# A change to a kernel

A Trainium2 kernel in raw Bass. Each change is traced through the code before it is run; then its result is given, and at the end why.

## The inputs

From the reference program:

~~~python
kernel_name = 'mk_gnn_resnorm_d1_gnn_r32_82b123'
~~~

The reference program's inputs, by name, type and shape:

~~~text
x: float32 [50000, 160]
src: int32 [50000]
dst: int32 [50000]
edge_attr_4: float32 [50000, 4]
edge_attr_8: float32 [50000, 8]
node_vec1: float32 [50000, 1]
L0_gnn_sc_w0: float32 [64, 64]
L0_gnn_sc_w1: float32 [32, 32]
L0_gnn_lin1_w0: float32 [64, 64]
L0_gnn_lin1_w1: float32 [32, 32]
L0_gnn_fc_w1: float32 [8, 64]
L0_gnn_fc_w2: float32 [64, 192]
L0_gnn_lin2_w0: float32 [96, 64]
L0_gnn_lin2_w1: float32 [96, 32]
L0_gnn_lin3_w: float32 [96, 1]
~~~

## The kernel

This version passes the check below. Parts that the changes do not touch are left out, as marked.

~~~python
import concourse.bass as bass
from concourse import mybir
from contextlib import ExitStack
import math
import numpy as np
P = 128
NS, NV, MU = 64, 96, 32
ROW = NS + NV
ROWA = ROW + 1
NW = 2 * NS + 2 * MU
EDGE_S = 8
OUTW = ROWA + MU
G = 4
SPARE = 8
RING = 48
X_RING = 48
GATHER_SEMS = 16
AHEAD = 60
TAIL = 10
HANDED = 2.0 ** -8
SLOTS = 4
CHUNK = 4
ROUNDS = 2
ZEROING = 3
BATCH = 7
LOADED = 3
STAGED = 4
Y_RING = 18
EPS = 1e-5
NEIGHBORS = 16.0
CONSTANTS = {
    "ident": (P, P), "weight": (P, 2 * P), "fc_w1": (2 * EDGE_S, 2 * NS), "fc_w2": (P, NW), "lin1_a": (P, ROW),
    "lin1_b": (NS, 2 * NS), "lin2_a": (P, NS + 1 + MU), "lin2_b": (P, OUTW), "sc_a": (P, ROW), "sc_b": (P, 2 * NS),
}
def batches_of(groups, first, last):
    sizes = first + [BATCH] * ((groups - sum(first) - sum(last)) // BATCH) + last
    starts = [sum(sizes[:b]) for b in range(len(sizes))]
    return list(zip(starts, sizes))
def wait(eng, sem, count):
    if count > 0:
        eng.wait_ge(sem, count)
def gnn_program(nc, xa, x_odd, x_last, src, dst, dst_rows, ea4, ea8t, constants, acc, out):
    fp32, i32 = mybir.dt.float32, mybir.dt.int32
    ALU, ACT = mybir.AluOpType, mybir.ActivationFunctionType
    NT = dst.shape[1]
    NPAIR = NT // 2
    NG = NT // G
    NODES = NT * P
    BATCHES = batches_of(NG, [2, BATCH - 2], [])
    NB = len(BATCHES)
    LOAD_OF = [(b, i) for b, (_, count) in enumerate(BATCHES) for i in range(count)]
    STATS = batches_of(NG, [], [4, BATCH - 4])
    NK = len(STATS)
    STAT_OF = [(k, i) for k, (_, count) in enumerate(STATS) for i in range(count)]
    REFINE = 10
    TAIL_FIRST, TAIL_MIDDLE = STATS[NK - 3][0], STATS[NK - 2][0]
    def after(k):
        g, count = STATS[k]
        return g + count
    def batch_rows(t, b):
        g, count = BATCHES[b]
        return t[g * G * P:(g + count) * G * P, :].rearrange("(p j) c -> p j c", p=P)
    ZEROS = acc.shape[0] // (SPARE * P)
    acc_z = acc.rearrange("(c p k) r -> c p (k r)", p=P, k=SPARE)
    with ExitStack() as ctx:
        def sb(name, shape, dt=fp32):
            return ctx.enter_context(nc.sbuf_tensor(name, shape, dt))
        def ps(name):
            return ctx.enter_context(nc.psum_tensor(name, [P, 512], fp32))
        def sem(name):
            return ctx.enter_context(nc.semaphore(name))
        constants_sb = sb("constants_sb", [P, constants.shape[1]])
        views, column = [], 0
        for rows, columns in CONSTANTS.values():
            views.append(constants_sb[0:rows, column:column + columns])
            column += columns
        ident_sb, weight_sb, fc_w1_sb, fc_w2_sb, lin1_a_sb, lin1_b_sb, lin2_a_sb, lin2_b_sb, sc_a_sb, sc_b_sb = views
        half_pi = sb("half_pi", [P, 1])
        back = sb("back", [P, 2])
        dst_f = sb("dst_f", [P, NT])
        spare_row = sb("spare_row", [P, NT], i32)
        to_spare = sb("to_spare", [P, NT])
        ea4_sb = sb("ea4_sb", [P, NT, 4])
        src_sb = sb("src_sb", [P, NT], i32)
        row_sb = sb("row_sb", [P, NT], i32)
        dst_i = row_sb
        is_last = sb("is_last", [P, NT])
        dstrow_sb = sb("dstrow_sb", [P, ROUNDS, 2 * CHUNK + 1, P], i32)
        CS_COLUMNS = LOADED * BATCH * G * ROWA
        shared = sb("shared", [P, CS_COLUMNS + Y_RING * G * ROW])
        cs_sb = shared[:, 0:CS_COLUMNS].rearrange("p (b j c) -> p b j c", b=LOADED, c=ROWA)
        y_sb = shared[:, CS_COLUMNS:CS_COLUMNS + Y_RING * G * ROW].rearrange("p (s j c) -> p s j c", s=Y_RING, c=ROW)
        at = 0
        def edge(columns):
            nonlocal at
            at += columns
            return shared[:, at - columns:at]
        comb_sb = edge(RING * 2 * ROWA).rearrange("p (s j c) -> p s j c", s=RING, j=2)
        feat_sb = edge(SLOTS * 2 * OUTW).rearrange("p (s j c) -> p s j c", s=SLOTS, j=2)
        xt_sb = edge(2 * 3 * P).rearrange("p (s c) -> p s c", s=2)
        h_sb = edge(2 * P).rearrange("p (s c) -> p s c", s=2)
# ... lines 102 to 113 left out
        XN_COLUMNS = LOADED * BATCH * G * ROWA
        x_shared = sb("x_shared", [P, XN_COLUMNS + LOADED * BATCH * G * (ROW - P)])
        xn_sb = x_shared[:, 0:XN_COLUMNS].rearrange("p (b j c) -> p b j c", b=LOADED, c=ROWA)
        xl_sb = x_shared[:, XN_COLUMNS:].rearrange("p (b c) -> p b c", b=LOADED)
        x_sb = x_shared[:, 0:X_RING * 2 * ROWA].rearrange("p (s c) -> p s c", s=X_RING)
        xnt_zeros = sb("xnt_zeros", [P, max(SPARE * ROWA, 2 * (G + 1) * P)])
        xnt_sb = xnt_zeros[:, 0:2 * (G + 1) * P].rearrange("p (s c) -> p s c", s=2)
        zeros = xnt_zeros[:, 0:SPARE * ROWA]
        NJ = BATCH * G
        angles = sb("angles", [P, 3, NJ])
# ... lines 124 to 133 left out
        var = sb("var", [P, 2, NJ])
        guess = sb("guess", [P, 2, NJ])
        fix = sb("fix", [P, NJ])
        fix2 = sb("fix2", [P, NJ])
        root = sb("root", [P, NJ])
        rstd_mean = sb("rstd_mean", [P, STAGED, 2, NJ])
        shift = sb("shift", [P, STAGED, NJ])
        XTZ, FPT, OC, W = (ctx.enter_context(nc.psum_tensor(n, [P, 2, 512], fp32)) for n in ("XTZ", "FPT", "OC", "W"))
        XT, Z, F, PT, OUT, COMB = XTZ[:, 0, :], XTZ[:, 1, :], FPT[:, 0, :], FPT[:, 1, :], OC[:, 0, :], OC[:, 1, :]
        xnt_banks = (XTZ, FPT)
        sc_banks = (W, OC)
        consts = sem("consts")
        idx_in = sem("idx_in")
        zeroed_tile = sem("zeroed_tile")
        acc_zeroed = [sem(f"acc_zeroed{s}") for s in range(ZEROING)]
        prep = sem("prep")
        weights_scaled = sem("weights_scaled")
        gathered = [sem(f"gathered{s}") for s in range(GATHER_SEMS)]
        src_in = sem("src_in")
        e8_in = [sem(f"e8_in{s}") for s in range(ROUNDS)]
        dstrow_in = [sem(f"dstrow_in{s}") for s in range(ROUNDS)]
        scattered = [sem(f"scattered{j}") for j in range(2)]
        xt_ready, z_ready, f_ready, w_ready = sem("xt_ready"), sem("z_ready"), sem("f_ready"), sem("w_ready")
        prodt_ready, out_ready, comb_ready = sem("prodt_ready"), sem("out_ready"), sem("comb_ready")
        h_done, xt_copied, f_copied, pt_copied = sem("h_done"), sem("xt_copied"), sem("f_copied"), sem("pt_copied")
        out_copied, comb_copied = sem("out_copied"), sem("comb_copied")
        q_done, prod_done, feat_done = sem("q_done"), sem("prod_done"), sem("feat_done")
        row_done = sem("row_done")
        tm_done, ts_done, vq_done, same_done, spare_done = (sem(n) for n in ("tm_done", "ts_done", "vq_done", "same_done", "spare_done"))
        last_done = sem("last_done")
        xn_in = [sem(f"xn_in{s}") for s in range(LOADED)]
        xl_in = [sem(f"xl_in{s}") for s in range(LOADED)]
        acc_in = [sem(f"acc_in{s}") for s in range(LOADED)]
        stored = [sem(f"stored{s}") for s in range(Y_RING)]
        xnt_ready, xnt_copied, sc_ready = sem("xnt_ready"), sem("xnt_copied"), sem("sc_ready")
        multiplied, angled, red_done, abs_done, trig_done, triga_done = (
            sem(n) for n in ("multiplied", "angled", "red_done", "abs_done", "trig_done", "triga_done"))
        times_sine, x_added, y_done, stats_done = sem("times_sine"), sem("x_added"), sem("y_done"), sem("stats_done")
        moments, guess_done, refined, mean_done, shift_done = (
            sem(n) for n in ("moments", "guess_done", "refined", "mean_done", "shift_done"))
        norm_done, norm_pool, norm_dve = sem("norm_done"), sem("norm_pool"), sem("norm_dve")
        chain = sem("chain")
        block = ctx.enter_context(nc.Block())
        @block.sync
        def _(sp):
            sp.dma_start(src_sb[:, :], src).then_inc(src_in, 16)
            sp.dma_start(constants_sb[:, :], constants).then_inc(consts, 16)
            sp.wait_ge(zeroed_tile, 1)
            for c in range(ZEROS):
                wait(sp, acc_zeroed[c % ZEROING], c // ZEROING * 16)
                sp.dma_start(acc_z[c, :, :], zeros[:, :]).then_inc(acc_zeroed[c % ZEROING], 16)
            for z in range(ZEROING):
                sp.wait_ge(acc_zeroed[z], 16 * len(range(z, ZEROS, ZEROING)))
            def load_x(b):
                g, count = BATCHES[b]
                if b >= LOADED:
                    over, groups = BATCHES[b - LOADED]
                    sp.wait_ge(x_added, over + groups)
                    sp.wait_ge(xnt_ready, over + groups)
                    sp.wait_ge(triga_done, b - LOADED + 1)
                sp.dma_start(xn_sb[:, b % LOADED, 0:count * G, :], batch_rows(xa, b)).then_inc(xn_in[b % LOADED], 16)
                sp.dma_start(xl_sb[:, b % LOADED, 0:count * P], batch_rows(x_last, b).rearrange("p j c -> p (j c)")
                             ).then_inc(xl_in[b % LOADED], 16)
            def load_acc(b):
                g, count = BATCHES[b]
                if b >= LOADED:
                    over, groups = BATCHES[b - LOADED]
                    sp.wait_ge(y_done, over + groups)
                sp.dma_start(cs_sb[:, b % LOADED, 0:count * G, :], batch_rows(acc, b)).then_inc(acc_in[b % LOADED], 16)
            def store(s):
                b = max(k for k in range(NB) if BATCHES[k][0] <= s)
                g, count = BATCHES[b]
                sp.wait_ge(norm_done, s + 1)
                if s >= TAIL_FIRST:
                    sp.wait_ge(norm_dve, s + 1 - TAIL_FIRST)
                if TAIL_FIRST <= s < TAIL_MIDDLE:
                    sp.wait_ge(norm_pool, s + 1 - TAIL_FIRST)
                sp.dma_start(batch_rows(out, b)[:, (s - g) * G:(s - g + 1) * G, :],
                             y_sb[:, s % Y_RING, :, :]).then_inc(stored[s % Y_RING], 16)
            sp.wait_ge(xt_ready, NPAIR)
            sp.wait_ge(q_done, NPAIR)
            for b in range(LOADED):
                load_x(b)
            for j in range(2):
                sp.wait_ge(scattered[j], 16 * NPAIR)
            for b in range(LOADED):
                load_acc(b)
            stores = 0
            for b in range(LOADED, NB):
                load_x(b)
                load_acc(b)
                g, count = BATCHES[b - 1]
                while stores < g - BATCH - 5:
                    store(stores)
                    stores += 1
            while stores < NG:
                store(stores)
                stores += 1
            for s in range(Y_RING):
                sp.wait_ge(stored[s], 16 * len(range(s, NG, Y_RING)))
        @block.gpsimd
        def _(pool):
            pool.memset(zeros[:, :], 0.0).then_inc(zeroed_tile, 1)
            pool.memset(half_pi[:, :], math.pi / 2).then_inc(prep, 1)
            pool.memset(back[:, :], 1.0 / HANDED).then_inc(prep, 1)
            pool.iota(spare_row[:, :], pattern=[[0, NPAIR], [P, 2]], base=NODES, channel_multiplier=1).then_inc(prep, 1)
            def gather(n):
                g, j = n // 2, n % 2
                sem_at, slot = g % GATHER_SEMS, g % X_RING
                if j == 0:
                    if g >= X_RING:
                        pool.wait_ge(xt_ready, g - X_RING + 1)
                        pool.wait_ge(q_done, g - X_RING + 1)
                    if g >= GATHER_SEMS:
                        pool.wait_ge(gathered[sem_at], g // GATHER_SEMS * 32)
                pool.indirect_dma_start(
                    out=x_sb[:, slot, j * ROWA:(j + 1) * ROWA], out_offset=None, in_=(xa, x_odd)[j],
                    in_offset=bass.IndirectOffsetOnAxis(ap=src_sb[:, n:n + 1], axis=0),
                ).then_inc(gathered[sem_at], 16)
            def scatter(t):
                k, j = t // 2, t % 2
                if j == 0:
                    pool.wait_ge(row_done, k + 1)
                pool.wait_ge(comb_copied, t + 1)
                if k > 0:
                    pool.wait_ge(scattered[j], 16 * k)
                pool.indirect_dma_start(
                    out=acc, out_offset=bass.IndirectOffsetOnAxis(ap=row_sb[:, t:t + 1], axis=0),
                    in_=comb_sb[:, k % RING, j, :], in_offset=None, compute_op=ALU.add,
                ).then_inc(scattered[j], 16)
            pool.wait_ge(src_in, 16)
            for n in range(2 * AHEAD):
                gather(n)
            for z in range(ZEROING):
                pool.wait_ge(acc_zeroed[z], 16 * len(range(z, ZEROS, ZEROING)))
            left, over = NT - 2 * AHEAD, NT - 2 * TAIL
            for t in range(NT):
                scatter(t)
                if t < over:
                    for n in range(t * left // over, (t + 1) * left // over):
                        gather(2 * AHEAD + n)
            def multiply_angle(b):
                g, count = BATCHES[b]
                n, slot = count * G, b % LOADED
                pool.wait_ge(acc_in[slot], (b // LOADED + 1) * 16)
                pool.wait_ge(xn_in[slot], (b // LOADED + 1) * 16)
                if b:
                    pool.wait_ge(red_done, b)
                pool.tensor_tensor(out=angles[:, 0, 0:n], in0=cs_sb[:, slot, 0:n, ROW], in1=xn_sb[:, slot, 0:n, 0],
                                   op=ALU.mult).then_inc(multiplied, 1)
            def scale_trig(b):
                n = BATCHES[b][1] * G
                pool.wait_ge(trig_done, b + 1)
                if b >= 2:
                    over, groups = BATCHES[b - 2]
                    pool.wait_ge(y_done, over + groups)
                    pool.wait_ge(times_sine, over + groups)
                attr = xn_sb[:, b % LOADED, 0:n, 0]
                for h in range(2):
                    last = pool.tensor_tensor(out=trig_a[:, b % 2, h, 0:n], in0=trig[:, b % 2, h, 0:n], in1=attr, op=ALU.mult)
                last.then_inc(triga_done, 1)
            def root_of(k):
                n, at = STATS[k][1] * G, k * REFINE
                v, w, t, u, y = var[:, k % 2, 0:n], guess[:, k % 2, 0:n], fix[:, 0:n], fix2[:, 0:n], root[:, 0:n]
                c = math.sqrt(ROW)
# ... lines 299 to 302 left out
                if k:
                    pool.wait_ge(refined, at)
                pool.tensor_tensor(out=t, in0=w, in1=w, op=ALU.mult).then_inc(refined, 1)
                yield
                pool.wait_ge(refined, at + 1)
                pool.tensor_tensor(out=t, in0=t, in1=v, op=ALU.mult).then_inc(refined, 1)
                yield
                pool.wait_ge(refined, at + 2)
                pool.tensor_scalar(u, t, 0.375, -1.25, ALU.mult, ALU.add).then_inc(refined, 1)
                yield
                pool.wait_ge(refined, at + 3)
                pool.tensor_tensor(out=t, in0=t, in1=u, op=ALU.mult).then_inc(refined, 1)
                yield
                pool.wait_ge(refined, at + 4)
                pool.tensor_scalar(u, t, 1.0, 1.875, ALU.mult, ALU.add).then_inc(refined, 1)
                yield
                pool.wait_ge(refined, at + 5)
                pool.tensor_tensor(out=y, in0=w, in1=u, op=ALU.mult).then_inc(refined, 1)
                yield
                pool.wait_ge(refined, at + 6)
                pool.tensor_tensor(out=t, in0=y, in1=y, op=ALU.mult).then_inc(refined, 1)
                yield
                pool.wait_ge(refined, at + 7)
                pool.tensor_tensor(out=t, in0=t, in1=v, op=ALU.mult).then_inc(refined, 1)
                yield
                pool.wait_ge(refined, at + 8)
                pool.tensor_scalar(u, t, -0.5 * c, 1.5 * c, ALU.mult, ALU.add).then_inc(refined, 1)
                yield
                pool.wait_ge(refined, at + 9)
                pool.tensor_tensor(out=rstd_mean[:, k % STAGED, 0, 0:n], in0=y, in1=u, op=ALU.mult).then_inc(refined, 1)
                yield
            def conv_times_sine(g):
                b, i = LOAD_OF[g]
                rows = slice(i * G, (i + 1) * G)
                if i == 0:
                    pool.wait_ge(triga_done, b + 1)
                cs = cs_sb[:, b % LOADED, rows, 0:ROW]
                sine = trig_a[:, b % 2, 1, rows].rearrange("p (g o) -> p g o", o=1).to_broadcast([P, G, ROW])
                pool.tensor_tensor(out=cs, in0=cs, in1=sine, op=ALU.mult).then_inc(times_sine, 1)
            def add_x(g):
                b, i = LOAD_OF[g]
                rows = slice(i * G, (i + 1) * G)
                cs = cs_sb[:, b % LOADED, rows, 0:ROW]
                pool.wait_ge(times_sine, g + 1)
                pool.tensor_tensor(out=cs, in0=cs, in1=xn_sb[:, b % LOADED, rows, 1:ROWA], op=ALU.add).then_inc(x_added, 1)
            def normalize_tail(g):
                k, i = STAT_OF[g]
                pool.wait_ge(shift_done, k + 1)
                n, y = i * G + 3, y_sb[:, g % Y_RING, 3, :]
                pool.tensor_scalar(y, y, rstd_mean[:, k % STAGED, 0, n:n + 1], shift[:, k % STAGED, n:n + 1],
                                   ALU.mult, ALU.add).then_inc(norm_pool, 1)
# ... lines 354 to 382 left out
        def _(pe):
            pe.wait_ge(consts, 16)
            pe.wait_ge(weights_scaled, 1)
            def combine(t):
                e, j = t // 2, t % 2
                if j == 0:
                    pe.wait_ge(feat_done, e + 1)
                    pe.wait_ge(same_done, e + 1)
                wait(pe, comb_copied, t)
                out_rows = COMB[:, j * ROWA:(j + 1) * ROWA]
                last = nc.tensor.matmul(out_rows, same_sb[:, e % SLOTS, j, 0:P], feat_sb[:, e % SLOTS, j, 0:ROWA],
                                        start=True, stop=t == 0)
                if t > 0:
# ... lines 396 to 399 left out
            for k in range(-1, NPAIR + 4):
                e, d, c, a = k - 4, k - 2, k - 1, k + 1
                if 0 <= e < NPAIR:
                    combine(2 * e)
                if 0 <= d < NPAIR:
                    pe.wait_ge(pt_copied, d + 1)
                    wait(pe, out_copied, d)
                    for j in range(2):
                        o = j * OUTW
# ... lines 409 to 412 left out
                    last.then_inc(out_ready, 1)
                if 0 <= e < NPAIR:
                    combine(2 * e + 1)
                if 0 <= c < NPAIR:
                    pe.wait_ge(prod_done, c + 1)
                    wait(pe, pt_copied, c)
                    for j in range(2):
                        nc.tensor.transpose(PT[:, j * P:(j + 1) * P], pa_sb[:, c % 2, j, :], ident_sb[:, :])
                    for j in range(2):
                        last = nc.tensor.transpose(PT[:, (2 + j) * P:(3 + j) * P], pb_sb[:, c % 2, j, :], ident_sb[:, :])
                    last.then_inc(prodt_ready, 1)
                if 0 <= k < NPAIR:
                    pe.wait_ge(xt_copied, k + 1)
                    wait(pe, f_copied, k)
                    for j in range(2):
                        nc.tensor.matmul(F[:, j * ROW:(j + 1) * ROW], xt_sb[:, k % 2, j * P:(j + 1) * P],
                                         lin1_a_sb[:, :], start=j == 0, stop=False)
                    last = nc.tensor.matmul(F[:, 0:2 * ROW].rearrange("p (j c) -> p j c", j=2)[:, :, 0:NS],
                                            xt_sb[0:NS, k % 2, 2 * P:3 * P],
                                            lin1_b_sb[:, :].rearrange("p (j c) -> p j c", j=2), start=False, stop=True)
                    last.then_inc(f_ready, 1)
                    pe.wait_ge(h_done, k + 1)
                    wait(pe, prod_done, k)
                    for j in range(2):
                        last = nc.tensor.matmul(W[:, j, 0:NW], h_sb[j * NS:(j + 1) * NS, k % 2, :],
                                                fc_w2_sb[j * NS:(j + 1) * NS, :], start=True, stop=True)
                    last.then_inc(w_ready, 1)
                if a < NPAIR:
                    chunk = a // CHUNK
                    pe.wait_ge(e8_in[chunk % ROUNDS], (chunk // ROUNDS + 1) * 16)
                    wait(pe, h_done, a)
                    nc.tensor.matmul(Z[:, 0:P], fc_w1_sb[:, :], e8_sb[:, chunk % ROUNDS, a % CHUNK, :],
                                     start=True, stop=True).then_inc(z_ready, 1)
                    pe.wait_ge(gathered[a % GATHER_SEMS], (a // GATHER_SEMS + 1) * 32)
                    wait(pe, xt_copied, a)
                    for b, column in enumerate((1, ROWA + ROW - P, 1 + P)):
                        last = nc.tensor.transpose(XT[:, b * P:(b + 1) * P], x_sb[:, a % X_RING, column:column + P],
                                                   ident_sb[:, :])
                    last.then_inc(xt_ready, 1)
            pe.wait_ge(xt_copied, NPAIR)
            pe.wait_ge(pt_copied, NPAIR)
            pe.wait_ge(prod_done, NPAIR)
            pe.wait_ge(comb_copied, NT)
            def transposes(g, b, i):
                if i == 0:
                    pe.wait_ge(xn_in[b % LOADED], (b // LOADED + 1) * 16)
                    pe.wait_ge(xl_in[b % LOADED], (b // LOADED + 1) * 16)
                if g >= 2:
                    pe.wait_ge(xnt_copied, g - 1)
                bank = xnt_banks[g % 2]
                for j in range(G):
                    nc.tensor.transpose(bank[:, 0, j * P:(j + 1) * P], xn_sb[:, b % LOADED, i * G + j, 1:1 + P], ident_sb[:, :])
                nc.tensor.transpose(bank[:, 1, 0:P], xl_sb[:, b % LOADED, i * P:(i + 1) * P], ident_sb[:, :]).then_inc(xnt_ready, 1)
            def self_connection(g):
                pe.wait_ge(xnt_copied, g + 1)
                if g >= 2:
                    pe.wait_ge(y_done, g - 1)
                banks, xnt = sc_banks[g % 2], xnt_sb[:, g % 2, :]
                for h in range(2):
# ... lines 472 to 489 left out
        def _(act):
            act.dma_start(dst_i[:, :], dst).then_inc(idx_in, 16)
            act.dma_start(ea4_sb[:, :, :], ea4).then_inc(idx_in, 16)
            def load_scalars(c):
                wait(act, z_ready, (c - ROUNDS + 1) * CHUNK)
                act.dma_start(e8_sb[:, c % ROUNDS, :, :], ea8t[c * CHUNK:(c + 1) * CHUNK, :, :].rearrange("k r e -> r k e")
                              ).then_inc(e8_in[c % ROUNDS], 16)
            def load_rows(c):
                wait(act, same_done, (c - ROUNDS + 1) * CHUNK)
                rows = dst_rows[2 * c * CHUNK:2 * (c + 1) * CHUNK + 1, :].rearrange("(o j) e -> o j e", o=1)
                act.dma_start(dstrow_sb[:, c % ROUNDS, :, :], rows.to_broadcast([P, 2 * CHUNK + 1, P])
                              ).then_inc(dstrow_in[c % ROUNDS], 16)
            def copy_combined(t):
                e, j = t // 2, t % 2
                act.wait_ge(comb_ready, t + 1)
                if j == 0:
                    act.wait_ge(last_done, e + 1)
                if e >= RING:
                    act.wait_ge(scattered[j], 16 * (e - RING + 1))
                nc.scalar.activation(comb_sb[:, e % RING, j, :], COMB[:, j * ROWA:(j + 1) * ROWA], ACT.Copy,
                                     scale=is_last[:, t:t + 1]).then_inc(comb_copied, 1)
            CHUNKS = NPAIR // CHUNK
# ... lines 512 to 514 left out
            for k in range(-1, NPAIR + 4):
# ... lines 516 to 536 left out
                if a < NPAIR:
                    act.wait_ge(z_ready, a + 1)
                    wait(act, w_ready, a - 1)
                    nc.scalar.activation(h_sb[:, a % 2, :], Z[:, 0:P], ACT.Silu, scale=1.0 / math.sqrt(8.0)
                                         ).then_inc(h_done, 1)
                    act.wait_ge(xt_ready, a + 1)
                    nc.scalar.copy(xt_sb[:, a % 2, :], XT[:, 0:3 * P]).then_inc(xt_copied, 1)
                    if (a + 1) % CHUNK == 0 and (a + 1) // CHUNK + 1 < CHUNKS and (a + 1) // CHUNK + 1 >= ROUNDS:
                        load_scalars((a + 1) // CHUNK + 1)
            act.wait_ge(prep, 3)
            def copy_transposed(g):
                act.wait_ge(xnt_ready, g + 1)
                if g >= 2:
                    act.wait_ge(sc_ready, g - 1)
                nc.scalar.copy(xnt_sb[:, g % 2, :], xnt_banks[g % 2][:, :, :].rearrange("p h c -> p (h c)")[:, 0:(G + 1) * P]
                               ).then_inc(xnt_copied, 1)
            def sines(b):
                n = BATCHES[b][1] * G
                act.wait_ge(red_done, b + 1)
                if b >= 2:
                    act.wait_ge(triga_done, b - 1)
                nc.scalar.activation(redabs[:, 0:n], red[:, b % 2, 0:n], ACT.Abs).then_inc(abs_done, 1)
                nc.scalar.activation(trig[:, b % 2, 1, 0:n], red[:, b % 2, 0:n], ACT.Sin)
                act.wait_ge(abs_done, b + 1)
                nc.scalar.activation(trig[:, b % 2, 0, 0:n], redabs[:, 0:n], ACT.Sin,
                                     bias=half_pi[:, :], scale=-1.0).then_inc(trig_done, 1)
            def normalize(s):
                k, i = STAT_OF[s]
                act.wait_ge(shift_done, k + 1)
                y = y_sb[:, s % Y_RING, :, :]
                for j in range(G if s < TAIL_FIRST else 2):
                    n = i * G + j
                    last = nc.scalar.activation(y[:, j, :], y[:, j, :], ACT.Identity, bias=shift[:, k % STAGED, n:n + 1],
                                                scale=rstd_mean[:, k % STAGED, 0, n:n + 1])
                last.then_inc(norm_done, 1)
# ... lines 572 to 591 left out
        def _(dve):
# ... lines 593 to 595 left out
            for w, s in ((fc_w2_sb, s64), (lin1_a_sb[0:NV, :], s32), (lin1_a_sb[NV:P, :], s64), (lin1_b_sb, s64), (sc_a_sb[0:NV, :], s32), (sc_a_sb[NV:P, :], s64), (sc_b_sb, s64),
                         (lin2_a_sb, s96 * HANDED), (lin2_b_sb, s96 * HANDED)):
                last = nc.vector.tensor_scalar(w[:, :], w[:, :], s, None, ALU.mult)
            last.then_inc(chain, 1)
            dve.wait_ge(chain, 1)
            nc.vector.tensor_scalar(lin2_a_sb[0:NS, NS:NS + 1], lin2_a_sb[0:NS, NS:NS + 1], 0.1, None, ALU.mult)
            nc.vector.tensor_scalar(lin2_b_sb[NV:P, :], lin2_b_sb[NV:P, :], 1.0 / math.sqrt(3.0), None,
                                    ALU.mult).then_inc(chain, 1)
            dve.wait_ge(chain, 2)
            nc.vector.tensor_scalar(lin2_b_sb[NV:P, ROW:ROWA], lin2_b_sb[NV:P, ROW:ROWA], 0.1, None,
                                    ALU.mult).then_inc(weights_scaled, 1)
            dve.wait_ge(idx_in, 32)
            nc.vector.tensor_copy(dst_f[:, :], dst_i[:, :]).then_inc(chain, 1)
            dve.wait_ge(chain, 3)
            dve.wait_ge(prep, 3)
            nc.vector.tensor_tensor(to_spare[:, :], spare_row[:, :], dst_f[:, :], ALU.subtract).then_inc(chain, 1)
            dve.wait_ge(chain, 4)
            for k in range(NPAIR + 3):
                d = k - 3
                if d >= 0:
                    o = feat_sb[:, d % SLOTS, :, :]
                    dve.wait_ge(out_copied, d + 1)
                    nc.vector.tensor_tensor(
                        vq_sb[:, :, :, :],
                        o[:, :, ROWA:OUTW].rearrange("p j (c o) -> p j c o", o=1).to_broadcast([P, 2, MU, 3]),
                        q_sb[:, d % SLOTS, :, 1:4].rearrange("p j (o c) -> p j o c", o=1).to_broadcast([P, 2, MU, 3]),
                        ALU.mult).then_inc(vq_done, 1)
                    chunk = d // CHUNK
                    if d % CHUNK == 0:
                        dve.wait_ge(dstrow_in[chunk % ROUNDS], (chunk // ROUNDS + 1) * 16)
                    wait(dve, comb_ready, 2 * (d - SLOTS) + 3)
                    for j in range(2):
                        r = d % CHUNK * 2 + j
                        last = nc.vector.scalar_tensor_tensor(
                            same_sb[:, d % SLOTS, j, :], dstrow_sb[:, chunk % ROUNDS, r:r + 2, :].rearrange("p b e -> p (b e)"),
                            dst_f[:, 2 * d + j:2 * d + j + 1], weight_sb[:, :], ALU.is_equal, ALU.mult,
                            accum_out=later_cnt[:, d % 2, j:j + 1])
                    last.then_inc(same_done, 1)
                    dve.wait_ge(vq_done, d + 1)
                    nc.vector.tensor_tensor(o[:, :, 0:NV], o[:, :, 0:NV],
                                            vq_sb[:, :, :, :].rearrange("p j c o -> p j (c o)"),
                                            ALU.add).then_inc(feat_done, 1)
                if k < NPAIR:
                    dve.wait_ge(gathered[k % GATHER_SEMS], (k // GATHER_SEMS + 1) * 32)
                    nc.vector.tensor_tensor(q_sb[:, k % SLOTS, :, :], ea4_sb[:, 2 * k:2 * k + 2, :],
                                            x_sb[:, k % X_RING, 0:2 * ROWA:2 * ROWA - 1].rearrange(
                                                "p (j o) -> p j o", o=1).to_broadcast([P, 2, 4]),
                                            ALU.mult).then_inc(q_done, 1)
                if d >= 0:
                    dve.wait_ge(same_done, d + 1)
                    nc.vector.scalar_tensor_tensor(shift_sb[:, d % 2, :], later_cnt[:, d % 2, :], 1.0,
                                                   to_spare[:, 2 * d:2 * d + 2], ALU.is_gt, ALU.mult
                                                   ).then_inc(spare_done, 1)
                    nc.vector.scalar_tensor_tensor(is_last[:, 2 * d:2 * d + 2], later_cnt[:, d % 2, :], 2.0,
                                                   back[:, :], ALU.is_lt, ALU.mult).then_inc(last_done, 1)
                if k < NPAIR:
                    f, q = f_sb[:, k % 2, :, :], q_sb[:, k % SLOTS, :, :]
                    w = W[:, :, 0:NW]
                    dve.wait_ge(q_done, k + 1)
                    dve.wait_ge(f_copied, k + 1)
                    nc.vector.tensor_tensor(tm_sb[:, :, :, :], f[:, :, NS:ROW].rearrange("p j (d c) -> p j d c", d=3),
                                            q[:, :, 1:4].rearrange("p j (d o) -> p j d o", o=1).to_broadcast([P, 2, 3, MU]),
                                            ALU.mult).then_inc(tm_done, 1)
                if d >= 0:
                    dve.wait_ge(spare_done, d + 1)
                    nc.vector.tensor_tensor(row_sb[:, 2 * d:2 * d + 2], shift_sb[:, d % 2, :],
                                            dst_f[:, 2 * d:2 * d + 2], ALU.add).then_inc(row_done, 1)
                if k < NPAIR:
                    dve.wait_ge(w_ready, k + 1)
                    wait(dve, prodt_ready, k - 1)
# ... lines 666 to 683 left out
            MAGIC = 1.5 * 2.0 ** 23
            PI = 3.1415925
            ANGLE_LINKS, MOMENT_LINKS = 4, 5
            X = mybir.AxisListType.X
            def by_group(t, count):
                return t[:, 0:count * G].rearrange("p (i j) -> p i j", j=G)
            def angle(b):
                count = BATCHES[b][1]
                n, at = count * G, b * ANGLE_LINKS
                tu, rd = turns[:, 0:count, 0:G], reduced[:, 0:count, 0:G]
                dve.wait_ge(multiplied, b + 1)
                nc.vector.tensor_scalar(tu, by_group(angles[:, 0, :], count), 1.0 / (2.0 * math.pi), MAGIC,
                                        ALU.mult, ALU.add).then_inc(angled, 1)
                yield
                dve.wait_ge(angled, at + 1)
                nc.vector.tensor_scalar(by_group(angles[:, 1, :], count), tu, -MAGIC, -C1, ALU.add, ALU.mult).then_inc(angled, 1)
                yield
                nc.vector.tensor_scalar(by_group(angles[:, 2, :], count), tu, -MAGIC, -C2, ALU.add, ALU.mult).then_inc(angled, 1)
                yield
                dve.wait_ge(angled, at + 3)
                nc.vector.tensor_reduce(rd, angles[:, :, 0:n].rearrange("p k (i j) -> p i j k", j=G), X, ALU.add
                                        ).then_inc(angled, 1)
                yield
                dve.wait_ge(angled, at + ANGLE_LINKS)
                if b >= 2:
                    dve.wait_ge(trig_done, b - 1)
                nc.vector.tensor_scalar(by_group(red[:, b % 2, :], count), rd, -PI, PI, ALU.max, ALU.min).then_inc(red_done, 1)
                yield
            def moments_of(k):
# ... lines 713 to 715 left out
                dve.wait_ge(stats_done, after(k))
                nc.vector.tensor_reduce(mdiff[:, 0:n], st[:, :, 1:5:3], X, ALU.subtract).then_inc(moments, 1)
                yield
                nc.vector.tensor_reduce(ms, st[:, :, 1:5:3].rearrange("p (i j) k -> p i j k", j=G), X, ALU.add).then_inc(moments, 1)
                yield
                dve.wait_ge(moments, at + 1)
                nc.vector.tensor_reduce(md2, by_group(mdiff, count).rearrange("p i (j o) -> p i j o", o=1).to_broadcast([P, count, G, 2]),
                                        X, ALU.mult).then_inc(moments, 1)
                yield
                dve.wait_ge(moments, at + 3)
                nc.vector.tensor_scalar(st[:, :, 8].rearrange("p (i j) -> p i j", j=G), md2, ROW / 4.0, ROW * EPS,
                                        ALU.mult, ALU.add).then_inc(moments, 1)
                yield
                dve.wait_ge(moments, at + 4)
                if k >= 2:
                    dve.wait_ge(refined, (k - 1) * REFINE)
                nc.vector.tensor_reduce(var[:, k % 2, 0:n], st[:, :, 2:9:3], X, ALU.add).then_inc(moments, 1)
                yield
                dve.wait_ge(moments, at + 5)
                nc.vector.tensor_scalar(guess[:, k % 2, 0:n].bitcast(i32), var[:, k % 2, 0:n].bitcast(i32),
                                        -0.5, 1597463007.0, ALU.mult, ALU.add).then_inc(guess_done, 1)
# ... lines 737 to 741 left out
            def mean_shift(k):
                n = STATS[k][1] * G
                dve.wait_ge(refined, (k + 1) * REFINE)
                dve.wait_ge(mean_done, k + 1)
                if k >= STAGED:
                    dve.wait_ge(norm_done, after(k - STAGED))
                nc.vector.tensor_reduce(shift[:, k % STAGED, 0:n], rstd_mean[:, k % STAGED, :, 0:n].rearrange("p r n -> p n r"),
                                        X, ALU.mult).then_inc(shift_done, 1)
# ... lines 750 to 764 left out
            def stats_tile(g, j):
                k, i = STAT_OF[g]
                if j == 0:
                    dve.wait_ge(y_done, g + 1)
                tile = nc.vector.bn_stats(stats[:, k % 2, i * G + j, 0:6], y_sb[:, g % Y_RING, j, :])
                if j == G - 1:
                    tile.then_inc(stats_done, 1)
            def normalize_tail(g, tiles):
                k, i = STAT_OF[g]
                dve.wait_ge(shift_done, k + 1)
                for j in tiles:
                    n = i * G + j
                    y = y_sb[:, g % Y_RING, j, :]
                    last = nc.vector.tensor_scalar(y, y, rstd_mean[:, k % STAGED, 0, n:n + 1], shift[:, k % STAGED, n:n + 1],
                                                   ALU.mult, ALU.add)
                last.then_inc(norm_dve, 1)
# ... lines 781 to 816 left out
def layouts(x, src, dst, edge_attr_4, edge_attr_8, node_vec1, sc_w0, sc_w1, lin1_w0, lin1_w1, fc_w1,
# ... lines 818 to 821 left out
    xa = np.zeros((rows, ROWA), f32)
    xa[:n, 0], xa[:n, 1:1 + NV], xa[:n, 1 + NV:] = node_vec1[:, 0], x[:, NS:], x[:, :NS]
    src_p = np.zeros(rows, np.int32)
# ... lines 825 to 827 left out
    ea4 = np.zeros((rows, 4), f32)
    ea4[:e] = edge_attr_4
    ea8 = np.zeros((rows, EDGE_S), f32)
    ea8[:e] = edge_attr_8
    def by_component(w, rows_grouped, cols_grouped):
        u, c = w.shape
        m = np.zeros((u, 3, c, 3), f32)
        for d in range(3):
            m[:, d, :, d] = w
        if rows_grouped:
            m = m.transpose(1, 0, 2, 3).reshape(3 * u, c, 3)
        else:
            m = m.reshape(3 * u, c, 3)
        if cols_grouped:
            m = m.transpose(0, 2, 1)
        return np.ascontiguousarray(m.reshape(3 * u, 3 * c))
    lin2_a = np.zeros((P, NS + 1 + MU), f32)
    lin2_a[:NS, :NS] = lin2_w0[:NS]
    lin2_a[:NS, NS] = lin3_w[:NS, 0]
    lin2_a[NS:, NS + 1:] = lin2_w1[:NS]
    lin2_b = np.zeros((P, OUTW), f32)
    lin2_b[:NV, :NV] = by_component(lin2_w1[NS:], True, False)
    lin2_b[NV:, NV:ROW] = lin2_w0[NS:]
    lin2_b[NV:, ROW] = lin3_w[NS:, 0]
    sc_a = np.zeros((P, ROW), f32)
    sc_a[:NV, :NV] = by_component(sc_w1, False, False)
    sc_a[NV:, NV:] = sc_w0[:P - NV]
    lin1_a = np.zeros((P, ROW), f32)
    lin1_a[:NV, NS:] = by_component(lin1_w1, False, True)
    lin1_a[NV:, :NS] = lin1_w0[:P - NV]
    def two_tiles(w):
        m = np.zeros((2 * w.shape[0], 2 * w.shape[1]), f32)
        m[:w.shape[0], :w.shape[1]] = m[w.shape[0]:, w.shape[1]:] = w
        return m
    order = np.arange(P)
    values = {
        "fc_w1": two_tiles(fc_w1),
        "fc_w2": np.concatenate([fc_w2, fc_w2]),
        "lin1_a": lin1_a,
        "lin1_b": two_tiles(lin1_w0[P - NV:]),
        "lin2_a": lin2_a,
        "lin2_b": lin2_b,
        "sc_a": sc_a,
        "sc_b": np.concatenate([two_tiles(sc_w0[P - NV:])] * 2),
        "ident": np.eye(P, dtype=f32),
        "weight": np.concatenate([np.triu(np.ones((P, P))), np.full((P, P), HANDED)], axis=1).astype(f32),
    }
    constants = np.concatenate([np.pad(values[name], ((0, P - shape[0]), (0, 0)))
                                for name, shape in CONSTANTS.items()], axis=1)
    return {
        "xa": xa,
        "x_odd": np.concatenate([xa[:, 1 + P:], xa[:, 1:1 + P], xa[:, :1]], axis=1),
        "x_last": np.ascontiguousarray(xa[:, 1 + P:]),
        "src": src_p.reshape(P, tiles),
        "dst": dst_p.reshape(P, tiles),
        "dst_rows": np.concatenate([dst_p.reshape(P, tiles).T, np.full((1, P), -1, np.int32)]),
        "ea4": ea4.reshape(P, tiles, 4),
        "ea8t": np.ascontiguousarray(ea8.reshape(P, tiles // 2, 2, EDGE_S).transpose(1, 2, 3, 0)
                                     ).reshape(tiles // 2, 2 * EDGE_S, P),
        "constants": constants,
    }
def kernel(x, src, dst, edge_attr_4, edge_attr_8, node_vec1, L0_gnn_sc_w0, L0_gnn_sc_w1, L0_gnn_lin1_w0,
           L0_gnn_lin1_w1, L0_gnn_fc_w1, L0_gnn_fc_w2, L0_gnn_lin2_w0, L0_gnn_lin2_w1, L0_gnn_lin3_w):
    import concourse.bacc as bacc
    from concourse.bass_utils import run_bass_kernel_spmd
    n = x.shape[0]
    tiles = -(-max(n + 1, src.shape[0]) // (P * 2 * G)) * 2 * G
    arrays = layouts(*(np.asarray(a) for a in (
        x, src, dst, edge_attr_4, edge_attr_8, node_vec1, L0_gnn_sc_w0, L0_gnn_sc_w1, L0_gnn_lin1_w0,
        L0_gnn_lin1_w1, L0_gnn_fc_w1, L0_gnn_fc_w2, L0_gnn_lin2_w0, L0_gnn_lin2_w1, L0_gnn_lin3_w)), tiles)
    nc = bacc.Bacc("TRN2", target_bir_lowering=False, num_devices=1)
    args = {k: nc.dram_tensor(k, a.shape, mybir.dt.from_np(a.dtype), kind="ExternalInput").ap()
            for k, a in arrays.items()}
    args["acc"] = nc.dram_tensor("acc", [(tiles + SPARE) * P, ROWA], mybir.dt.float32, kind="Internal").ap()
    args["out"] = nc.dram_tensor("out", [tiles * P, ROW], mybir.dt.float32, kind="ExternalOutput").ap()
    gnn_program(nc, **args)
    r = run_bass_kernel_spmd(nc, [arrays], core_ids=[0])
    got = r.results[0]["out"][:n]
    return np.concatenate([got[:, NV:], got[:, :NV]], axis=1)
~~~

## The check

Each version is built for the chip and then run in the instruction-level simulator with its race detector on. The run must end, and the outputs must be finite and agree with the reference within bounds. A version can fail by a data race, a semaphore race, a deadlock, NaN or inf, wrong values, a read of memory that it has not written, or a refusal by the build. The simulator fills memory that was never written with NaN and refuses most reads of bytes that still belong to an earlier tile.

## Change 1, to the kernel above

~~~diff
--- before.py
+++ after.py
@@ -17,6 +17,7 @@
 GATHER_SEMS = 16
 AHEAD = 60
 TAIL = 10
+SP_FIRST, SP_STEP, SP_COUNT = 80, 28, 5
 HANDED = 2.0 ** -8
 SLOTS = 4
 CHUNK = 4
@@ -39,7 +40,7 @@
 def wait(eng, sem, count):
     if count > 0:
         eng.wait_ge(sem, count)
-def gnn_program(nc, xa, x_odd, x_last, src, dst, dst_rows, ea4, ea8t, constants, acc, out):
+def gnn_program(nc, xa, x_odd, x_last, src, src_rows, dst, dst_rows, ea4, ea8t, constants, acc, out):
     fp32, i32 = mybir.dt.float32, mybir.dt.int32
     ALU, ACT = mybir.AluOpType, mybir.ActivationFunctionType
     NT = dst.shape[1]
@@ -60,6 +61,14 @@
     def batch_rows(t, b):
         g, count = BATCHES[b]
         return t[g * G * P:(g + count) * G * P, :].rearrange("(p j) c -> p j c", p=P)
+    SP_PAIRS = [SP_FIRST + SP_STEP * n for n in range(SP_COUNT)]
+    POOL_PAIRS = [g for g in range(NPAIR) if g not in SP_PAIRS]
+    def wait_gathered(eng, g):
+        if g in SP_PAIRS:
+            eng.wait_ge(sp_gathered[SP_PAIRS.index(g)], 2 * P * 16)
+        else:
+            n = POOL_PAIRS.index(g)
+            eng.wait_ge(gathered[n % GATHER_SEMS], (n // GATHER_SEMS + 1) * 32)
     ZEROS = acc.shape[0] // (SPARE * P)
     acc_z = acc.rearrange("(c p k) r -> c p (k r)", p=P, k=SPARE)
     with ExitStack() as ctx:
@@ -146,10 +155,12 @@
         idx_in = sem("idx_in")
         zeroed_tile = sem("zeroed_tile")
         acc_zeroed = [sem(f"acc_zeroed{s}") for s in range(ZEROING)]
-        prep = sem("prep")
+        prep, spare_read = sem("prep"), sem("spare_read")
         weights_scaled = sem("weights_scaled")
         gathered = [sem(f"gathered{s}") for s in range(GATHER_SEMS)]
+        sp_gathered = [sem(f"sp_gathered{n}") for n in range(SP_COUNT)]
         src_in = sem("src_in")
+        rows_in = [sem(f"rows_in{r}") for r in range(3)]
         e8_in = [sem(f"e8_in{s}") for s in range(ROUNDS)]
         dstrow_in = [sem(f"dstrow_in{s}") for s in range(ROUNDS)]
         scattered = [sem(f"scattered{j}") for j in range(2)]
@@ -184,6 +195,25 @@
                 sp.dma_start(acc_z[c, :, :], zeros[:, :]).then_inc(acc_zeroed[c % ZEROING], 16)
             for z in range(ZEROING):
                 sp.wait_ge(acc_zeroed[z], 16 * len(range(z, ZEROS, ZEROING)))
+            def load_indices(t):
+                r = t % 3
+                sp.dma_start(spare_row[0:1, r * P:(r + 1) * P], src_rows[:, t * P:(t + 1) * P]).then_inc(rows_in[r], 16)
+            def gather_rows(t):
+                n, j, r = t // 2, t % 2, t % 3
+                g = SP_PAIRS[n]
+                if t + 1 < 2 * SP_COUNT:
+                    load_indices(t + 1)
+                sp.wait_ge(xt_ready, g - X_RING + 1)
+                sp.wait_ge(q_done, g - X_RING + 1)
+                sp.wait_ge(rows_in[r], (t // 3 + 1) * 16)
+                for p in range(P):
+                    row = sp.value_load(spare_row[0:1, r * P + p:r * P + p + 1], min_val=0, max_val=NODES - 1)
+                    sp.dma_start(x_sb[p:p + 1, g % X_RING, j * ROWA:(j + 1) * ROWA], (xa, x_odd)[j][bass.ds(row, 1), :]
+                                 ).then_inc(sp_gathered[n], 16)
+            sp.wait_ge(spare_read, 1)
+            load_indices(0)
+            for t in range(2 * SP_COUNT):
+                gather_rows(t)
             def load_x(b):
                 g, count = BATCHES[b]
                 if b >= LOADED:
@@ -238,17 +268,17 @@
             pool.memset(back[:, :], 1.0 / HANDED).then_inc(prep, 1)
             pool.iota(spare_row[:, :], pattern=[[0, NPAIR], [P, 2]], base=NODES, channel_multiplier=1).then_inc(prep, 1)
             def gather(n):
-                g, j = n // 2, n % 2
-                sem_at, slot = g % GATHER_SEMS, g % X_RING
+                g, j = POOL_PAIRS[n // 2], n % 2
+                sem_at, slot, column = n // 2 % GATHER_SEMS, g % X_RING, 2 * g + j
                 if j == 0:
                     if g >= X_RING:
                         pool.wait_ge(xt_ready, g - X_RING + 1)
                         pool.wait_ge(q_done, g - X_RING + 1)
-                    if g >= GATHER_SEMS:
-                        pool.wait_ge(gathered[sem_at], g // GATHER_SEMS * 32)
+                    if n // 2 >= GATHER_SEMS:
+                        pool.wait_ge(gathered[sem_at], n // 2 // GATHER_SEMS * 32)
                 pool.indirect_dma_start(
                     out=x_sb[:, slot, j * ROWA:(j + 1) * ROWA], out_offset=None, in_=(xa, x_odd)[j],
-                    in_offset=bass.IndirectOffsetOnAxis(ap=src_sb[:, n:n + 1], axis=0),
+                    in_offset=bass.IndirectOffsetOnAxis(ap=src_sb[:, column:column + 1], axis=0),
                 ).then_inc(gathered[sem_at], 16)
             def scatter(t):
                 k, j = t // 2, t % 2
@@ -266,7 +296,7 @@
                 gather(n)
             for z in range(ZEROING):
                 pool.wait_ge(acc_zeroed[z], 16 * len(range(z, ZEROS, ZEROING)))
-            left, over = NT - 2 * AHEAD, NT - 2 * TAIL
+            left, over = 2 * len(POOL_PAIRS) - 2 * AHEAD, NT - 2 * TAIL
             for t in range(NT):
                 scatter(t)
                 if t < over:
@@ -443,7 +473,7 @@
                     wait(pe, h_done, a)
                     nc.tensor.matmul(Z[:, 0:P], fc_w1_sb[:, :], e8_sb[:, chunk % ROUNDS, a % CHUNK, :],
                                      start=True, stop=True).then_inc(z_ready, 1)
-                    pe.wait_ge(gathered[a % GATHER_SEMS], (a // GATHER_SEMS + 1) * 32)
+                    wait_gathered(pe, a)
                     wait(pe, xt_copied, a)
                     for b, column in enumerate((1, ROWA + ROW - P, 1 + P)):
                         last = nc.tensor.transpose(XT[:, b * P:(b + 1) * P], x_sb[:, a % X_RING, column:column + P],
@@ -608,8 +638,8 @@
             nc.vector.tensor_copy(dst_f[:, :], dst_i[:, :]).then_inc(chain, 1)
             dve.wait_ge(chain, 3)
             dve.wait_ge(prep, 3)
-            nc.vector.tensor_tensor(to_spare[:, :], spare_row[:, :], dst_f[:, :], ALU.subtract).then_inc(chain, 1)
-            dve.wait_ge(chain, 4)
+            nc.vector.tensor_tensor(to_spare[:, :], spare_row[:, :], dst_f[:, :], ALU.subtract).then_inc(spare_read, 1)
+            dve.wait_ge(spare_read, 1)
             for k in range(NPAIR + 3):
                 d = k - 3
                 if d >= 0:
@@ -636,7 +666,7 @@
                                             vq_sb[:, :, :, :].rearrange("p j c o -> p j (c o)"),
                                             ALU.add).then_inc(feat_done, 1)
                 if k < NPAIR:
-                    dve.wait_ge(gathered[k % GATHER_SEMS], (k // GATHER_SEMS + 1) * 32)
+                    wait_gathered(dve, k)
                     nc.vector.tensor_tensor(q_sb[:, k % SLOTS, :, :], ea4_sb[:, 2 * k:2 * k + 2, :],
                                             x_sb[:, k % X_RING, 0:2 * ROWA:2 * ROWA - 1].rearrange(
                                                 "p (j o) -> p j o", o=1).to_broadcast([P, 2, 4]),
@@ -879,6 +909,8 @@
         "x_odd": np.concatenate([xa[:, 1 + P:], xa[:, 1:1 + P], xa[:, :1]], axis=1),
         "x_last": np.ascontiguousarray(xa[:, 1 + P:]),
         "src": src_p.reshape(P, tiles),
+        "src_rows": np.ascontiguousarray(src_p.reshape(P, tiles // 2, 2)[:, SP_FIRST:SP_FIRST + SP_STEP * SP_COUNT:SP_STEP, :]
+                                         .transpose(1, 2, 0)).reshape(1, SP_COUNT * 2 * P),
         "dst": dst_p.reshape(P, tiles),
         "dst_rows": np.concatenate([dst_p.reshape(P, tiles).T, np.full((1, P), -1, np.int32)]),
         "ea4": ea4.reshape(P, tiles, 4),
~~~

### Trace

1. The diff, in order.
 - New constants SP_FIRST, SP_STEP, SP_COUNT = 80, 28, 5, and a parameter `src_rows`.
 - `SP_PAIRS`, `POOL_PAIRS` and `wait_gathered`, which maps a pair to a semaphore and a value.
 - Semaphores `spare_read`, `sp_gathered` (5) and `rows_in` (3).
 - SP: `load_indices` and `gather_rows` write `spare_row` row 0 and slots of `x_sb`, between the zeroing and `load_x`.
 - Pool: `gather` walks `POOL_PAIRS`; `left` shrinks.
 - PE and DVE call `wait_gathered`.
 - DVE: `to_spare` increments `spare_read` instead of `chain`.
 - Host: the new array `src_rows`.

2. The pairs. SP_PAIRS is 80, 108, 136, 164, 192, so NPAIR must exceed 192. The node count is 50000, by the printed inputs. `batches_of` needs NG divisible by 7, and tiles are a multiple of 8. NT = 392 (NG 98, NPAIR 196) fits both. If NPAIR were 192 or less, the host slice would yield fewer than five pairs and its `reshape` would raise an error. The printed lines do not contradict 196, which is used below.

3. Host layout. `src_p.reshape(P, tiles // 2, 2)[:, 80:220:28, :]` has shape (128, 5, 2). The transpose gives (5, 2, 128), flattened to 1280, so offset t*128+p with t = 2n+j holds `src` of partition p, column 2g+j. Pool uses `column = 2 * g + j`, the same indexing. `src_p` is int32 and `spare_row` is i32. `arrays` supplies the DRAM argument by name. Even and odd j pick `xa` and `x_odd` as in the Pool gather, and both halves are 161 wide. The allocation of `rows` is partly left out in `layouts`; `x_odd` is built from `xa`, so their row counts agree.

4. Space in `spare_row`. Slots r = 0..2 cover columns 0..383 of row 0; NT = 392 holds them. No SBUF tensor is added. Semaphores: about 103 printed before, 9 more, under the 256 on the core, of which some are reserved.

5. Who owns `spare_row` when SP writes it? Pool's iota is the third `prep` increment. DVE does `dve.wait_ge(prep, 3)`, reads it into `to_spare` and increments `spare_read` on completion. SP does `sp.wait_ge(spare_read, 1)` before `load_indices(0)`. Thus iota, DVE read and DMA write are chained. No other printed line reads `spare_row`.

6. The `chain` semaphore. Its fourth increment is gone, with the matching `dve.wait_ge(chain, 4)`. The DVE wait on `spare_read` gives the same order for `to_spare` and for the `dst_f` uses. Earlier waits of 1, 2 and 3 keep their increments. No printed later line waits on `chain`; the left-out lines cannot be judged.

7. Index ring by hand. t=0: load_indices(1) goes to slot 1, then SP waits `rows_in[0]` at 16. t=1: load into slot 2, wait `rows_in[1]` at 16. t=2: load_indices(3) writes slot 0, whose 128 `value_load` reads all occurred in t=0. Could such a read still be open? Each register feeds the following `dma_start` on the same sequencer, which needs the value to form its address, and the whole of t=1 follows. `rows_in[0]` had been awaited at 16 before its second increment, so wait 32 at t=3 has one meaning. Last, t=9: no load, slot 0, wait (9//3+1)*16 = 64; slot 0 was loaded for t = 0, 3, 6, 9, four times. It agrees.

8. Operands of the row DMAs. Destination `x_sb[p:p+1, g % 48, j*161:(j+1)*161]` is one SBUF partition; source is a dynamic DRAM row. Both are fp32, so no cast is involved, and SP issues by HWDGE as the skill's DMA page allows for plain copies. `max_val=NODES-1` admits every source row index below tiles*P. A full 16 arrives per DMA whatever the number of engines used.

9. `sp_gathered[n]` receives 2*128 increments of 16 = 4096; consumers wait for exactly `2 * P * 16`. Many DMAs share the semaphore in flight, and the DMA page warns about intermediate values. Only the sum of all of them is awaited, so no subset can satisfy it. The Trainium skill does not state a maximum semaphore value. A limit below 4096 would break this; `scattered` already reaches 16*196 = 3136.

10. Slot reuse in `x_sb`. For g=80 the slot is 32, last held by pair 32. SP waits `xt_ready` 33 and `q_done` 33: PE's transposes and DVE's product on pair 32 are complete. Those consumers had waited for pair 32's gather, so its write landed too. For g=192 the slot is 0, previously pair 144, with waits at 145. Pairs at distance 48 or 96 within SP_PAIRS do not exist (differences 28, 56, 84, 112), so the previous owner is always a Pool pair. The next owner of slot 32 is pair 128 from Pool, which cannot be before pair 80: it waits `xt_ready` 81, and pair 80's transpose waited for `sp_gathered[0]`. This holds on both consumer engines.

11. Pool counts. Pair 79 has n=79: semaphore 15, value 160. Pair 81 has n=80: semaphore 0, value 192. `gather` uses `n // 2`, the same position, and waits the earlier value n//16*32 before incrementing. Last: pair 195 has n=190: semaphore 14, value 12*32 = 384; positions 14, 30, ..., 190 are 12. `wait_gathered` agrees. Reading column 2g+j from `src_sb` is needed since n is now a position, and it is there.

12. Could progress stop? Pool's scatter of pair s needs PE iteration k=s+4, after transposes through pair s+4. Pool has issued 60 + s*(191-60)/186 positions by then. s=0: 60 pairs. s=100: position 130, about pair 132. s=186: all 191. The lead stays at 10 or more, above 5. Backward, gather of pair g waits `xt_ready` g-47, while PE can be stopped by `comb_sb` with RING 48 only about 53 pairs beyond the scatters. At the start g=59 needs pair 11. Later leads shrink from 60, so the wait is met.

13. SP's own waits. PE at pair 80 needs SP, which needs xt_ready 33: PE got there without SP. After t=1, SP waits for xt_ready 61, and pair 108 is needed only much later. ACT's loads come on ACT's queue and wait directly on nothing from SP. The zeroing precedes the gathers and depends on Pool's first memset only. Stores and `load_x` come after, with `load_x` behind `xt_ready` and `q_done` at NPAIR, so the aliased `x_shared` bytes are not overwritten early; all SP row DMAs have been consumed by then.

14. Weighing. No fault has been met on the printed lines. The riskiest new access is the row DMA into a live ring slot; `sp.wait_ge(xt_ready, g - X_RING + 1)` with its `q_done` twin closes it. The `spare_row` reuse is closed by `spare_read`. Residual doubts are the builder's treatment of 1280 register loads, a semaphore value of 4096, and left-out `chain` uses. The forecast is a pass.

Verdict before the run: it passes the check (chance of passing: 80 in 100).

### Result

The version passed the check. It also gave the right result on a Trainium2 chip.

## Why change 1 passed

A near version was refused by the build:

~~~text
AssertionError: ran out of SBUF while allocating tensor shift (dt.float32[128, 4, 28]); need 448B, have 128B (base=229216, top=229344)
  line 930, in kernel: gnn_program(nc, **args)
  line 150, in gnn_program: shift = sb("shift", [P, STAGED, NJ])
  line 76, in sb: return ctx.enter_context(nc.sbuf_tensor(name, shape, dt))
~~~

From that version to this one:

~~~diff
--- before.py
+++ after.py
@@ -93,5 +93,4 @@
         src_sb = sb("src_sb", [P, NT], i32)
         row_sb = sb("row_sb", [P, NT], i32)
-        src_row_sb = sb("src_row_sb", [1, SP_COUNT * 2 * P], i32)
         dst_i = row_sb
         is_last = sb("is_last", [P, NT])
@@ -157,9 +156,10 @@
         zeroed_tile = sem("zeroed_tile")
         acc_zeroed = [sem(f"acc_zeroed{s}") for s in range(ZEROING)]
-        prep = sem("prep")
+        prep, spare_read = sem("prep"), sem("spare_read")
         weights_scaled = sem("weights_scaled")
         gathered = [sem(f"gathered{s}") for s in range(GATHER_SEMS)]
         sp_gathered = [sem(f"sp_gathered{n}") for n in range(SP_COUNT)]
-        src_in, rows_in = sem("src_in"), sem("rows_in")
+        src_in = sem("src_in")
+        rows_in = [sem(f"rows_in{r}") for r in range(3)]
         e8_in = [sem(f"e8_in{s}") for s in range(ROUNDS)]
         dstrow_in = [sem(f"dstrow_in{s}") for s in range(ROUNDS)]
@@ -190,5 +190,4 @@
             sp.dma_start(src_sb[:, :], src).then_inc(src_in, 16)
             sp.dma_start(constants_sb[:, :], constants).then_inc(consts, 16)
-            sp.dma_start(src_row_sb[:, :], src_rows).then_inc(rows_in, 16)
             sp.wait_ge(zeroed_tile, 1)
             for c in range(ZEROS):
@@ -197,17 +196,23 @@
             for z in range(ZEROING):
                 sp.wait_ge(acc_zeroed[z], 16 * len(range(z, ZEROS, ZEROING)))
-            def gather_rows(n):
+            def load_indices(t):
+                r = t % 3
+                sp.dma_start(spare_row[0:1, r * P:(r + 1) * P], src_rows[:, t * P:(t + 1) * P]).then_inc(rows_in[r], 16)
+            def gather_rows(t):
+                n, j, r = t // 2, t % 2, t % 3
                 g = SP_PAIRS[n]
+                if t + 1 < 2 * SP_COUNT:
+                    load_indices(t + 1)
                 sp.wait_ge(xt_ready, g - X_RING + 1)
                 sp.wait_ge(q_done, g - X_RING + 1)
-                for j in range(2):
-                    for p in range(P):
-                        at = (2 * n + j) * P + p
-                        row = sp.value_load(src_row_sb[0:1, at:at + 1], min_val=0, max_val=NODES - 1)
-                        sp.dma_start(x_sb[p:p + 1, g % X_RING, j * ROWA:(j + 1) * ROWA], (xa, x_odd)[j][bass.ds(row, 1), :]
-                                     ).then_inc(sp_gathered[n], 16)
-            sp.wait_ge(rows_in, 16)
-            for n in range(SP_COUNT):
-                gather_rows(n)
+                sp.wait_ge(rows_in[r], (t // 3 + 1) * 16)
+                for p in range(P):
+                    row = sp.value_load(spare_row[0:1, r * P + p:r * P + p + 1], min_val=0, max_val=NODES - 1)
+                    sp.dma_start(x_sb[p:p + 1, g % X_RING, j * ROWA:(j + 1) * ROWA], (xa, x_odd)[j][bass.ds(row, 1), :]
+                                 ).then_inc(sp_gathered[n], 16)
+            sp.wait_ge(spare_read, 1)
+            load_indices(0)
+            for t in range(2 * SP_COUNT):
+                gather_rows(t)
             def load_x(b):
                 g, count = BATCHES[b]
@@ -634,6 +639,6 @@
             dve.wait_ge(chain, 3)
             dve.wait_ge(prep, 3)
-            nc.vector.tensor_tensor(to_spare[:, :], spare_row[:, :], dst_f[:, :], ALU.subtract).then_inc(chain, 1)
-            dve.wait_ge(chain, 4)
+            nc.vector.tensor_tensor(to_spare[:, :], spare_row[:, :], dst_f[:, :], ALU.subtract).then_inc(spare_read, 1)
+            dve.wait_ge(spare_read, 1)
             for k in range(NPAIR + 3):
                 d = k - 3
~~~

The tightest place is SBUF space. The near version declared `src_row_sb = sb("src_row_sb", [1, SP_COUNT * 2 * P], i32)`. That is 1280 int32 values, or 5120 bytes, and the allocator reserves them on all 128 partitions although only one row is used. Its build stopped at `shift`: 448 bytes needed, 128 left, so 320 too many.

The passing version drops that tensor and stages the indices in three 128-column slots of row 0 of `spare_row`, which already exists. At `shift` this turns a shortage of 320 bytes into about 4800 to spare. The deciding rule, that every tensor must fit below the top, comes from the message.

The reuse then has to be safe. Before the change, `spare_row` is written by Pool's iota and read once in the printed code, into `to_spare`. That read now carries `.then_inc(spare_read, 1)`, and SP does `sp.wait_ge(spare_read, 1)` before `load_indices(0)`. Each slot's loads are counted by its own `rows_in[r]`. Slot 0, refilled during t=2, was last read in t=0.

The row DMAs enter a live ring. `sp.wait_ge(xt_ready, g - X_RING + 1)` and the `q_done` twin ensure that the earlier pair was consumed, and `wait_gathered` asks for the full 4096. What happens without these waits is not run.

The trace in hindsight. The forecast was right. Step 4, with slots ending at column 383 and "No SBUF tensor is added", covers the space that stopped the near version, though without a byte count; step 5 closes the reuse and step 10 the ring. Step 5's "No other printed line reads `spare_row`" holds for the iota's values, while SP's own `value_load` reads of the tensor are taken up in step 7.

Step 2 guesses NT = 392, and steps 4, 9, 11 and 12 use the guess. Step 6 leaves any `chain` use in omitted lines open. Step 7's view of the register loads is an inference. The pass, in the simulator and on the chip, settles the doubts about the 1280 register loads, a semaphore at 4096 and unseen `chain` waits for this kernel.

To carry over. When a change needs a small staging buffer in a kernel whose SBUF is nearly full, count its bytes per partition, since a one-row tensor still costs its row on all of them. If it borrows an existing tensor instead, find that tensor's last reader and the semaphore that orders the first new write after it.
